# A change to a kernel

A Trainium2 kernel in raw Bass. Each change is traced through the code before it is run; then its result is given, and at the end why.

## The inputs

From the reference program:

~~~python
kernel_name = 'mk_adaln_ffn_d2_seqx_r4_91ae7b'
~~~

The reference program's inputs, by name, type and shape:

~~~text
x: float32 [32, 64, 1024]
cond_128: float32 [32, 128]
fside_S_0: float32 [64]
L0_cond_weight: float32 [64, 16, 9]
L0_cond_c_weight: float32 [64, 128]
L0_ffn_W: float32 [1024, 1024]
L0_ffn_b: float32 [1024]
L0_ffn_A: float32 [64, 1024]
L0_ffn_B: float32 [1024, 64]
L0_ffn_gate_w: float32 [4, 1024]
L0_ffn_gate_b: float32 [4]
L1_cond_W0: float32 [128, 128]
L1_cond_b0: float32 [128]
L1_cond_W1: float32 [128, 128]
L1_cond_b1: float32 [128]
L1_cond_W2: float32 [128, 8]
L1_cond_b2: float32 [8]
L1_cond_weight: float32 [8, 64, 64, 1]
L1_cond_bias_k: float32 [8, 64]
L1_ffn_W_base: float32 [1024, 1024]
L1_ffn_b_base: float32 [1024]
L1_ffn_W_router: float32 [8, 1024]
L1_ffn_b_router: float32 [8]
L1_ffn_lora_A: float32 [8, 1024, 16]
L1_ffn_lora_B: float32 [8, 16, 1024]
~~~

## The kernel

This version passes the check below. Parts that the changes do not touch are left out, as marked.

~~~python
from contextlib import ExitStack
import numpy as np
import concourse.bass as bass
from concourse import mybir
F32 = mybir.dt.float32
F32R = mybir.dt.float32r
ALU = mybir.AluOpType
ACT = mybir.ActivationFunctionType
AX_X = mybir.AxisListType.X
P = 128
NB, CH, D = 32, 64, 1024
TILES = NB * CH // P
PAIRS = TILES // 2
NCH = D // P
HK = NCH // 2
BANK = 512
GROUPS, TAPS, PAD = 4, 9, 4
GC = CH // GROUPS
POS = P // GC
QB = D // POS
QX = QB + 1
TOEP = 2 * POS + POS - 1
RANK = 64
RANKS = (8, 16, 32, 64)
HID0 = RANK + len(RANKS)
BIAS_HI, BIAS_LO = 64, 96
ROWS0 = BIAS_LO + 1
EXP, ER = 8, 16
HID1 = EXP * ER + EXP
W0COLS, W1COLS = D + HID0, D + HID1
FULL = 2
HALF = (432, 464)
PLAIN = (W0COLS - 2 * HALF[0], W1COLS - 2 * HALF[1])
REST = (D - 2 * HALF[0], D - 2 * HALF[1])
HMAX, PMAX = max(HALF), max(PLAIN)
# ... lines 36 to 39 left out
SLOTS = 7
P1, P2, P3, P4, P5, P6, P7 = range(7)
SUMS_AT = (T1, T3, T4, T2)
T_AT = {i: SUMS_AT.index(i) for i in SUMS_AT}
KMIX = 8
OQ = P // (2 * KMIX)
MIXES = CH // OQ
EMB = 128
WARM = 7
# ... lines 49 to 52 left out
PACK = PK_B0 + 2
RW_FS = 0
RW_GB = RW_FS + CH
RW_B2 = RW_GB + len(RANKS)
RW_RB = RW_B2 + KMIX
ROW = RW_RB + EXP
FR_C = ROW
FR_CW = FR_C + NB
FR_TAPS = FR_CW + CH
FRONT = FR_TAPS + GROUPS * 2 * P
AGG_PAIR, PREP_FIRST, PREP_LAST = 2, 3, 6
def layer(g):
    return g // PAIRS
def build(nc, x, xblk, front, wcat0, bcat0, bias0, wcat1, bcat1, b_base, pack, mixw, bias_k, out):
    x_t = x.rearrange("(t n) c h -> t (n c) h", n=2)
    out_t = out.rearrange("(t n) c h -> t (n c) h", n=2)
    def scratch(name, shape):
        return nc.dram_tensor(name, shape, F32, kind="Internal").ap()
# ... lines 71 to 75 left out
    with ExitStack() as ctx:
        def sb(name, shape, dt=F32):
            return ctx.enter_context(nc.sbuf_tensor(name, shape, dt))
        def bank(name):
            return ctx.enter_context(nc.psum_tensor(name, [P, BANK], F32))
        def sem(name):
            return ctx.enter_context(nc.semaphore(name))
        with (nc.sbuf_tensor("wb_raw", [P, SLOTS, HK, HMAX], F32) as wb_raw,
              nc.sbuf_tensor("wp_place", [P, NCH, 2, PMAX], F32) as wp_place,
              nc.sbuf_tensor("lb_place", [P, 2, D], F32) as lb_place):
# ... lines 86 to 91 left out
        with nc.sbuf_tensor("wb_rows", [P, SLOTS, HK, HMAX], F32) as wb_rows:
# ... lines 93 to 104 left out
        u_sb = sb("u_sb", [P, 2, P])
        ut_hi = sb("ut_hi", [P, 2, P], F32R)
        ut_lo = sb("ut_lo", [P, 2, P], F32R)
# ... lines 108 to 113 left out
        ident = sb("ident", [P, P])
# ... lines 115 to 127 left out
        kw = sb("kw", [P, 8])
# ... lines 129 to 132 left out
        with nc.sbuf_tensor("w_raw", [P, NCH, W0COLS], F32) as w_raw:
# ... lines 134 to 136 left out
        with nc.sbuf_tensor("praw", [P, 4, HMAX], F32) as praw:
            pass
        prep_lo = sb("prep_lo", [P, 4, HMAX], F32R)
        with nc.sbuf_tensor("kernels_sb", [P, TILES * P], F32) as kernels_sb:
# ... lines 141 to 145 left out
        b_m, b_u = bank("b_m"), bank("b_u")
# ... lines 147 to 169 left out
        uthi_done, uthi_second, utlo_done = sem("uthi_done"), sem("uthi_second"), sem("utlo_done")
# ... lines 171 to 185 left out
        gated, ut_done = sem("gated"), sem("ut_done")
# ... lines 187 to 196 left out
        LAST = 2 * PAIRS - 1
        GATE0, GATE1 = 7, 6
        N_CONSTS = 9 + EXP
        CONVS = 2 * TILES
        def hi(part):
            return part.bitcast(F32)
        def region(q):
            return q // 2, *((0, BANK) if q % 2 == 0 else (BANK, D))
        def slot_b(part, i, l):
            return part[:, i, :, 0:HALF[l]]
        def slot_weights(i, l):
            if l == 1 and i == T2:
                return prep_hi[:, :, :], prep_lo[:, :, :]
            return slot_b(wb_hi, i, l), slot_b(wb_lo, i, l)
        def rows(q, g, a, b):
            if g == PAIRS - 1 and q % 2 == 1:
                at = FR_TAPS + BANK * (q // 2) + a - BANK
                return first_in[:, at:at + b - a]
            return (xs_turn if g == PAIRS else xs)[q // 2][:, a:b]
        def raw_block(kc, i):
            h = HALF[0]
            return w_raw[:, kc + HK * (i // 2), h * (i % 2):h * (i % 2) + h]
        def prep_block(i):
            return praw[:, i, :]
        def slot_part(part, i, n):
            return part[:, i, HK // 2 * n:HK // 2 * (n + 1), 0:HALF[1]]
        def plain_part(part, n):
            return part[:, HK * n:HK * (n + 1), 0:PLAIN[1]]
        def rank_part(part, n):
            return part[:, D // 2 * n:D // 2 * (n + 1)]
        def wide(s):
            return b_p[s][:, 0:2 * PMAX].rearrange("p (v c) -> p v c", v=2)
        def made(g):
            return g - FULL + 1
        def a_free(eng, op, g):
            if 1 <= g <= FULL:
                eng.wait_ge(dense0_done, 2 * g - 1 + op // 2)
            elif g > FULL:
                if op == A11:
                    eng.wait_ge(p_done[P1], made(g - 1))
                if op == A12:
                    eng.wait_ge(p_done[P2], made(g - 1))
                if op == A21:
                    eng.wait_ge(pl_done, 2 * g)
                if op == A22:
                    eng.wait_ge(p_done[P4], made(g - 1))
        S_ORDER = (S1, S3, S2, S4)
        @block.sync
        def _(sp):
            def load_blocks(T):
                if T < TILES:
                    sp.dma_start(blk[T % 2][:, :], xblk[T]).then_inc(blk_loaded[T % 2], 16)
                elif T < 2 * TILES:
                    sp.dma_start(blk[T % 2][:, 0:D], x1_t[T - TILES]).then_inc(blk_loaded[T % 2], 16)
            def load_rows(g):
                if g <= LAST:
                    l = layer(g)
                    src = (ctx_d, aggb_d)[l].rearrange("(g n) c -> g (n c)", n=4)[g - PAIRS * l]
                    sp.dma_start(ctx_row[:, :, :].rearrange("p t c -> p (t c)"),
                                 src.partition_broadcast(P)).then_inc(ctx_loaded, 16)
            def load_agg(g):
                if PAIRS <= g <= LAST:
                    t = 2 * (g - PAIRS)
                    sp.dma_start(agg[:, :, :], agg_d[t:t + 2].rearrange("t p c -> p t c")).then_inc(agg_loaded, 16)
            def load_w(k):
                sp.dma_start(w_raw[:, k, :], wcat0[:, k, :]).then_inc(w_loaded[k], 16)
            def load_x(q, g):
                l = layer(g)
                s, a, b = region(q)
                sp.dma_start(rows(q, g, a, b), (x_t, x1_t)[l][2 * (g - PAIRS * l) + s][:, a:b]).then_inc(x_loaded[q], 16)
            def store_x(q, g):
                l = layer(g)
                s, a, b = region(q)
                sp.dma_start((x1_t, out_t)[l][2 * (g - PAIRS * l) + s][:, a:b], rows(q, g, a, b)).then_inc(x_stored[q], 16)
            def stored(q, g):
                sp.wait_ge(x_stored[q], 16 * (g + 1))
            half = FR_TAPS + GROUPS * P
# ... lines 274 to 328 left out
            for g in range(1, LAST + 1):
# ... lines 330 to 340 left out
                    if not turns:
                        stored(3, g - 1)
                        stored(1, g - 1)
                    if not turns and g != PAIRS:
                        load_x(3, g)
                        load_x(1, g)
                if g < LAST:
                    sp.wait_ge(mix_done, 2 * (2 * g + 2) + 2)
                    load_blocks(2 * g + 4)
                sp.wait_ge(fin11, g + 1)
                sp.wait_ge(finq[0], g + 1)
                store_x(0, g)
                stored(0, g)
                if g < LAST and not turns:
                    load_x(0, g + 1)
                if g < LAST:
                    sp.wait_ge(mix_done, 2 * (2 * g + 3) + 2)
                    load_blocks(2 * g + 5)
                    if g == PAIRS - 2:
                        load_x(3, g + 1)
                        load_x(1, g + 1)
                        sp.wait_ge(agg_stored, 16)
                    load_agg(g + 2)
                    sp.wait_ge(sum_done, 2 * (2 * g + 3) + 2)
                    load_rows(g + 2)
                if turns:
                    sp.wait_ge(p_done[P6], made(g))
                    for q in (0, 3, 1, 2):
                        load_x(q, g + 1)
                sp.wait_ge(fin21, g + 1)
                sp.wait_ge(finq[1], g + 1)
                store_x(2, g)
                stored(2, g)
                if g < LAST and not turns:
                    load_x(2, g + 1)
            sp.wait_ge(fin22, LAST + 1)
            store_x(3, LAST)
            sp.wait_ge(fin12, LAST + 1)
            store_x(1, LAST)
            for q in range(4):
                stored(q, LAST)
        @block.gpsimd
        def _(pool):
            pool.memset(ones[:, :], 1.0).then_inc(consts, 1)
            pool.memset(ident[:, :], 0.0).then_inc(consts, 1)
            pool.wait_ge(consts, 2)
            pool.affine_select(out=ident[:, :], in_=ident[:, :], compare_op=ALU.not_equal, fill=1.0, base=0,
# ... lines 388 to 396 left out
            pool.wait_ge(consts, N_CONSTS - 3)
            pool.memset(hi(ut_lo[RANK:P, :, :]), 0.0).then_inc(consts, 1)
            pool.wait_ge(consts, N_CONSTS - 2)
            pool.memset(hi(ut_lo[BIAS_HI:BIAS_HI + 1, :, :]), 1.0).then_inc(consts, 1)
            pool.wait_ge(consts, N_CONSTS - 1)
            pool.memset(hi(ut_lo[BIAS_LO:BIAS_LO + 1, :, :]), 1.0).then_inc(consts, 1)
            pool.wait_ge(consts, N_CONSTS)
            def sums(g):
# ... lines 405 to 409 left out
                pool.wait_ge(s_sum, n + 1)
                pool.tensor_tensor(mixed[:, A21, :, :], mixed[:, A11, :, :], mixed[:, A21, :, :], ALU.subtract).then_inc(s_sum, 1)
                pool.wait_ge(s_sum, n + 2)
                pool.tensor_tensor(mixed[:, A11, :, :], mixed[:, A22, :, :], mixed[:, A11, :, :], ALU.subtract).then_inc(s_sum, 1)
                pool.wait_ge(alo_done[A12], g + 1)
                pool.wait_ge(s_sum, n + 3)
                pool.tensor_tensor(mixed[:, A12, :, :], mixed[:, A12, :, :], mixed[:, A11, :, :], ALU.subtract).then_inc(s_sum, 1)
            def prep(g):
                n = 4 * (g - PREP_FIRST)
                pool.wait_ge(prep_raw, 32 * (g - PREP_FIRST + 1))
                pool.wait_ge(gated, 4 * (2 * g + 2))
                pool.tensor_tensor(prep_block(0), prep_block(1), prep_block(0), ALU.subtract).then_inc(prep_sum, 1)
                pool.tensor_tensor(prep_block(1), prep_block(3), prep_block(1), ALU.subtract).then_inc(prep_sum, 1)
                pool.wait_ge(prep_sum, n + 2)
                pool.tensor_tensor(prep_block(3), prep_block(3), prep_block(0), ALU.subtract).then_inc(prep_sum, 1)
                pool.wait_ge(prep_sum, n + 3)
                pool.tensor_tensor(prep_block(2), prep_block(2), prep_block(3), ALU.subtract).then_inc(prep_sum, 1)
            def add_base(q, g):
                if PAIRS <= g <= LAST:
                    s, a, b = region(q)
                    pool.wait_ge(x_loaded[q], 16 * (g + 1))
                    x_rows = rows(q, g, a, b)
                    pool.tensor_tensor(x_rows, x_rows, bbase[:, a:b], ALU.add).then_inc(x_biased[q], 1)
# ... lines 433 to 435 left out
            for g in range(FULL, LAST + 1):
                if PREP_FIRST <= g <= PREP_LAST:
                    prep(g)
                if g == PAIRS:
                    pool.wait_ge(s_bbase, 16)
                    pool.wait_ge(gated, 4 * (2 * g + 2))
                    for q in (0, 3, 1, 2):
                        add_base(q, g)
                else:
                    add_base(2, g)
                    if g > PAIRS:
                        pool.wait_ge(gated, 4 * (2 * g + 2))
                    add_base(3, g)
                    add_base(1, g)
# ... lines 450 to 454 left out
        def _(act):
            def split_w(k):
                i = (B11, B21)[k // HK]
                h = HALF[0]
                act.wait_ge(w_loaded[k], 16)
                act.copy(wb_hi[:, i:i + 2, k % HK, 0:h],
                         w_raw[:, k, 0:2 * h].rearrange("p (i c) -> p i c", i=2)).then_inc(whi_done, 1)
                act.copy(wp_hi[:, k, 0:PLAIN[0]], w_raw[:, k, 2 * h:]).then_inc(whi_done, 1)
            T_MADE = {T1: 1, T3: 2, T2: 3, T4: 4}
            def split_t(i, kc):
                act.wait_ge(t_sum, 4 * kc + T_MADE[i])
                act.copy(wb_hi[:, i, kc, 0:HALF[0]], raw_block(kc, T_AT[i])).then_inc(thi_done[i], 1)
            def gelu(m):
                act.wait_ge(mlp_mm, m + 1)
                act.activation(hg[:, m, :], b_m[:, NB * m:NB * m + NB], ACT.Gelu,
                               bias=pk[:, PK_B0 + m:PK_B0 + m + 1]).then_inc(mlp_h, 1)
            def split_a(op, g):
                T = 2 * g + op // 2
                if layer(g) == 0:
                    act.wait_ge(sum_done, 2 * T + 2)
                else:
                    act.wait_ge(sum_done, 2 * T + 1 + op % 2)
                a_free(act, op, g)
                act.copy(a_hi[:, op, :, :], mixed[:, op, :, :]).then_inc(ahi_done[op], 1)
            S_AT = {S1: A22, S2: A11, S3: A21, S4: A12}
            S_USER = {S1: P5, S2: P6, S3: P7, S4: P3}
            def split_s(i, g):
                act.wait_ge(s_sum, 4 * (g - FULL) + S_ORDER.index(i) + 1)
                if g > FULL:
                    act.wait_ge(p_done[S_USER[i]], made(g - 1))
                else:
                    for t in (T1, T2, T3, T4):
                        act.wait_ge(tlo_done[t], HK)
                act.copy(s_hi[:, i, :, :], mixed[:, S_AT[i], :, :]).then_inc(shi_done[i], 1)
            def split_ut(T):
                s, g = T % 2, T // 2
                act.wait_ge(ut_done, T + 1)
                if g > 0:
                    act.wait_ge((c12_done, c22_done)[s], g)
                act.copy(ut_hi[:, s, :], b_u[:, P * s:P * s + P]).then_inc(uthi_done, 1)
                if T < TILES:
                    act.copy(ut_lo[0:RANK, s, :], b_u[0:RANK, P * s:P * s + P]).then_inc(uthi_second, 1)
            def gate_exp(T):
                if T < TILES:
                    act.wait_ge(gate_max, T + 1)
                    act.activation(ex[:, :], sc[:, 0:4], ACT.Exp, bias=st[:, 0:1],
                                   accum_out=st[:, 1:2]).then_inc(exp_done, 1)
            def prep_load(g):
                if g > PREP_FIRST:
                    act.wait_ge(prep_stored, 32 * (g - PREP_FIRST))
                kc = g - PREP_FIRST
                for n in range(2):
                    act.dma_start(praw[:, 2 * n:2 * n + 2, :].rearrange("p b c -> p (b c)"),
                                  wcat1[:, kc + HK * n, 0:2 * HMAX]).then_inc(prep_raw, 16)
            PREP_MADE = (1, 2, 4, 3)
            def prep_split(b, g):
                n = g - PREP_FIRST
                act.wait_ge(prep_sum, 4 * n + PREP_MADE[b])
                if g == PREP_FIRST:
                    act.wait_ge(agg_stored, 16)
                else:
                    act.wait_ge(prep_stored, 32 * n)
                act.copy(prep_hi[:, b, :], prep_block(b)).then_inc(phi_done, 1)
            def prep_store(g):
                kc = g - PREP_FIRST
                act.wait_ge(plo_done, 4 * (kc + 1))
                n = 4 if g < PREP_LAST else SUMS_AT.index(T2)
                for dst, part in zip(ts_d, (prep_hi, prep_lo)):
                    act.dma_start(dst[0:n, :, kc, :].rearrange("s p c -> p s c"), hi(part[:, 0:n, :])).then_inc(prep_stored, 16)
            def place_kernels(half):
                act.wait_ge(agg_zero, 1)
                act.wait_ge(agg_mm, half + 1)
                src = b_m[:, :].rearrange("p (o t) -> p t o", t=TILES)
                dst = kernels_sb[:, :].rearrange("p (t n o) -> p t n o", t=TILES, n=2)
                for n in range(2):
                    rows_ = slice(CH * n, CH * n + CH)
                    act.copy(dst[rows_, :, n, CH // 2 * half:CH // 2 * (half + 1)], src[rows_]).then_inc(agg_read, 1)
            def load_slot(i, product):
                act.wait_ge(p_done[product], made(PAIRS - 1))
                if i in SUMS_AT:
                    act.wait_ge(prep_stored, 32 * (PREP_LAST - PREP_FIRST + 1))
                    for src, part in zip(ts_d, slot_weights(i, 1)):
                        act.dma_start(hi(part), src[SUMS_AT.index(i)]).then_inc(slot_loaded[i], 16)
                else:
                    first = HK * (i in (B21, B22))
                    at = HALF[1] * (i == B22)
                    act.dma_start(slot_b(wb_raw, i, 1), wcat1[:, first:first + HK, at:at + HALF[1]]).then_inc(slot_loaded[i], 16)
            def load_home():
                act.wait_ge(prep_stored, 32 * (PREP_LAST - PREP_FIRST + 1))
                for src, part in zip(ts_d, (prep_hi, prep_lo)):
                    act.dma_start(hi(part[:, 0:HK - 1, :]), src[SUMS_AT.index(T2)][:, 0:HK - 1, :]).then_inc(slot_loaded[T2], 16)
            def split_slot(i):
                act.wait_ge(slot_loaded[i], 16)
                for n in range(2):
                    act.copy(slot_part(wb_hi, i, n), slot_part(wb_raw, i, n)).then_inc(slot_hi[i], 1)
            def split_plain():
                act.wait_ge(wp_loaded, 16)
                for n in range(2):
                    act.copy(plain_part(wp_hi, n), plain_part(wp_raw, n)).then_inc(plain_hi, 1)
            def split_rank():
                act.wait_ge(lb_loaded, 16)
                for n in range(2):
                    act.copy(rank_part(lb_hi, n), rank_part(lb_raw, n)).then_inc(rank_hi, 1)
            act.dma_start(blk[0][:, 0:GROUPS * QX], xblk[0][:, 0:GROUPS * QX]).then_inc(s_sample[0], 16)
            act.dma_start(bk[:, :], bias_k).then_inc(s_mlp, 16)
            split_w(0)
            act.wait_ge(sum_done, 1)
            act.wait_ge(first_sum, 1)
            act.copy(a_hi[:, A11, 0, :], mixed[:, A11, 0, :]).then_inc(first_hi, 1)
            act.copy(a_hi[:, A11, 1:, :], mixed[:, A11, 1:, :]).then_inc(ahi_done[A11], 1)
            for k in range(1, 4):
                split_w(k)
# ... lines 567 to 571 left out
            act.wait_ge(s_lb, 16)
            act.copy(lb_hi[:, :], xs[1][:, :]).then_inc(lbhi_done, 1)
            act.wait_ge(s_bias0, 16)
            act.copy(lb_lo[BIAS_HI:ROWS0, :], bias_raw[BIAS_HI:ROWS0, :]).then_inc(lbhi_done, 1)
            act.wait_ge(consts, N_CONSTS)
            gate_exp(0)
# ... lines 578 to 608 left out
            for g in range(FULL, LAST + 1):
# ... lines 610 to 619 left out
                if g == PAIRS - 1:
                    act.wait_ge(pl_done, 2 * PAIRS)
                    act.dma_start(wp_raw[:, :, 0:PLAIN[1]], wcat1[:, :, 2 * HALF[1]:]).then_inc(wp_loaded, 16)
                gate_exp(2 * g + 1)
                if g == PAIRS - 1:
                    load_slot(B11, P1)
                if g == PAIRS:
                    act.wait_ge(c12_done, PAIRS)
                    act.wait_ge(c22_done, PAIRS)
                    act.dma_start(lb_raw[:, :], bcat1).then_inc(lb_loaded, 16)
                    load_slot(B22, P3)
                    load_slot(T3, P7)
                split_ut(2 * g)
                if g < LAST:
                    split_a(A11, g + 1)
                if prepares:
                    prep_split(0, g)
                    prep_split(1, g)
                if g == PAIRS - 1:
                    load_slot(B21, P2)
                if g == PAIRS:
                    split_rank()
                if g < LAST:
                    split_a(A12, g + 1)
                split_ut(2 * g + 1)
                if prepares:
                    prep_split(3, g)
                    prep_split(2, g)
                if g == PAIRS - 1:
                    split_plain()
                    load_slot(T4, P4)
                    split_slot(B11)
                    load_slot(T1, P5)
                    split_slot(B21)
                if g == PAIRS:
                    split_slot(B22)
                if prepares:
# ... lines 657 to 669 left out
        def _(dve):
            def split_w_main(k):
                i = (B11, B21)[k // HK]
                h = HALF[0]
                dve.wait_ge(whi_done, 2 * k + 1)
                dve.tensor_tensor(wb_lo[:, i:i + 2, k % HK, 0:h], w_raw[:, k, 0:2 * h].rearrange("p (i c) -> p i c", i=2),
                                  hi(wb_hi[:, i:i + 2, k % HK, 0:h]), ALU.subtract).then_inc(wlo_done, 1)
            def split_w_plain(k):
                dve.wait_ge(whi_done, 2 * k + 2)
                dve.tensor_tensor(wp_lo[:, k, 0:PLAIN[0]], w_raw[:, k, 2 * HALF[0]:],
                                  hi(wp_hi[:, k, 0:PLAIN[0]]), ALU.subtract).then_inc(wlo_done, 1)
            def split_w(k):
                split_w_main(k)
                split_w_plain(k)
            def split_t(i, kc):
                dve.wait_ge(thi_done[i], kc + 1)
                dve.tensor_tensor(wb_lo[:, i, kc, 0:HALF[0]], raw_block(kc, T_AT[i]), hi(wb_hi[:, i, kc, 0:HALF[0]]),
                                  ALU.subtract).then_inc(tlo_done[i], 1)
            def t_sums(kc):
                dve.tensor_tensor(raw_block(kc, 0), raw_block(kc, 1), raw_block(kc, 0), ALU.subtract).then_inc(t_sum, 1)
                dve.tensor_tensor(raw_block(kc, 1), raw_block(kc, 3), raw_block(kc, 1), ALU.subtract).then_inc(t_sum, 1)
                dve.wait_ge(t_sum, 4 * kc + 1)
                dve.tensor_tensor(raw_block(kc, 3), raw_block(kc, 3), raw_block(kc, 0), ALU.subtract).then_inc(t_sum, 1)
                dve.wait_ge(t_sum, 4 * kc + 3)
                dve.tensor_tensor(raw_block(kc, 2), raw_block(kc, 2), raw_block(kc, 3), ALU.subtract).then_inc(t_sum, 1)
            def first_sums():
                dve.tensor_tensor(mixed[:, A22, :, :], mixed[:, A21, :, :], mixed[:, A22, :, :], ALU.add).then_inc(s_sum, 1)
                dve.tensor_tensor(mixed[:, A21, :, :], mixed[:, A11, :, :], mixed[:, A21, :, :], ALU.subtract).then_inc(s_sum, 1)
                dve.wait_ge(s_sum, 1)
                dve.tensor_tensor(mixed[:, A11, :, :], mixed[:, A22, :, :], mixed[:, A11, :, :], ALU.subtract).then_inc(s_sum, 1)
                dve.wait_ge(s_sum, 3)
                dve.tensor_tensor(mixed[:, A12, :, :], mixed[:, A12, :, :], mixed[:, A11, :, :], ALU.subtract).then_inc(s_sum, 1)
            def prep_split(b, g):
                n = 4 * (g - PREP_FIRST)
                dve.wait_ge(phi_done, n + (1, 2, 4, 3)[b])
                dve.wait_ge(prep_sum, n + 4)
                dve.tensor_tensor(prep_lo[:, b, :], prep_block(b), hi(prep_hi[:, b, :]), ALU.subtract).then_inc(plo_done, 1)
            def split_slot(i, n):
                dve.wait_ge(slot_hi[i], n + 1)
                dve.tensor_tensor(slot_part(wb_lo, i, n), slot_part(wb_raw, i, n), hi(slot_part(wb_hi, i, n)),
                                  ALU.subtract).then_inc(slot_lo[i], 1)
            def split_plain():
                for n in range(2):
                    dve.wait_ge(plain_hi, n + 1)
                    dve.tensor_tensor(plain_part(wp_lo, n), plain_part(wp_raw, n), hi(plain_part(wp_hi, n)),
                                      ALU.subtract).then_inc(plain_lo, 1)
            def split_rank():
                for n in range(2):
                    dve.wait_ge(rank_hi, n + 1)
                    dve.tensor_tensor(rank_part(lb_lo, n), rank_part(lb_raw, n), hi(rank_part(lb_hi, n)),
                                      ALU.subtract).then_inc(rank_lo, 1)
            def mix_bank(T, n):
                if T < 2:
                    return (b_m, b_w)[n]
                if T < 2 * FULL + 2:
                    return ((b_m, b_x), (b_y, b_m))[T % 2][n]
                return ((b_m, b_y), (b_m, b_z))[T % 2][n]
            def sum_mix(T, n):
                s, g = T % 2, T // 2
                if 1 <= g <= FULL:
                    dve.wait_ge(alo_done[2 * s], g)
                    dve.wait_ge(alo_done[2 * s + 1], g)
                elif g > FULL:
                    for i in ((S2, S4), (S1, S3))[s]:
                        dve.wait_ge(slo_done[i], made(g - 1))
                if g > 0:
                    dve.wait_ge(ctx_loaded, 16 * g)
                dve.wait_ge(mix_done, 2 * T + n + 1)
                src = mix_bank(T, n)
                if T < TILES:
                    row = ctx_row[:, s:s + 1, CH * n:CH * n + CH].to_broadcast([P, POS, CH])
                    dst = mixed[:, 2 * s:2 * s + 2, :, CH * n:CH * n + CH].rearrange("p q a c -> p (q a) c")
                    dve.tensor_tensor(dst, src[:, :].rearrange("p (a c) -> p a c", c=CH), row, ALU.add).then_inc(sum_done, 1)
                else:
                    row = ctx_row[:, s:s + 1, :].to_broadcast([P, HK, P])
                    dve.tensor_tensor(mixed[:, 2 * s + n, :, :], src[:, :].rearrange("p (a c) -> p a c", c=P), row,
                                      ALU.add).then_inc(sum_done, 1)
            def split_a(op, g):
                dve.wait_ge(ahi_done[op], g + 1)
                dve.tensor_tensor(a_lo[:, op, :, :], mixed[:, op, :, :], hi(a_hi[:, op, :, :]),
                                  ALU.subtract).then_inc(alo_done[op], 1)
            S_AT = {S1: A22, S2: A11, S3: A21, S4: A12}
            def split_s(i, g):
                dve.wait_ge(shi_done[i], made(g))
                dve.tensor_tensor(s_lo[:, i, :, :], mixed[:, S_AT[i], :, :], hi(s_hi[:, i, :, :]),
                                  ALU.subtract).then_inc(slo_done[i], 1)
            def split_ut(T):
                s = T % 2
                src = b_u[:, P * s:P * s + P]
                dve.wait_ge(uthi_done, T + 1)
                if T < TILES:
                    dve.tensor_tensor(ut_hi[RANK:P, s, :], src[RANK:P, :], hi(ut_hi[RANK:P, s, :]),
                                      ALU.subtract).then_inc(utlo_done, 1)
                else:
                    dve.tensor_tensor(ut_lo[:, s, :], src, hi(ut_hi[:, s, :]), ALU.subtract).then_inc(utlo_done, 1)
            def hidden(T):
                l = layer(T // 2)
                both = wide(T % 2)[:, :, REST[l]:PLAIN[l]]
                dve.wait_ge(pl_done, T + 1)
                if T < 2 * FULL:
                    return both[:, 0, :]
                if T > 2 * FULL:
                    dve.wait_ge(gated, 4 * T)
                total = hid_sb[:, 0:PLAIN[l] - REST[l]]
                dve.tensor_reduce(total, both.rearrange("p v c -> p c v"), AX_X, ALU.add).then_inc(hid_done, 1)
                dve.wait_ge(hid_done, T - 2 * FULL + 1)
                return total
            def gate0(T):
                links = [0]
                def link(ins):
                    links[0] += 1
                    ins.then_inc(gate_op, 1)
                    dve.wait_ge(gate_op, GATE0 * T + links[0])
                s = T % 2
                hid = hidden(T)
                if T > 1:
                    dve.wait_ge(ut_done, T - 1)
                link(dve.tensor_tensor(sc[:, 0:4], hid[:, RANK:HID0], rw[:, RW_GB:RW_GB + 4], ALU.add))
                link(dve.tensor_tensor_scan(pm[:, 0:4], sc[:, 0:4], sc[:, 0:4], -3.4e38, ALU.max, ALU.max))
                dve.tensor_scalar(st[:, 0:1], pm[:, 3:4], -1.0, None, ALU.mult).then_inc(gate_max, 1)
                link(dve.tensor_scalar(keep[:, 1:4], pm[:, 0:3], pm[:, 3:4], None, ALU.is_lt))
                dve.wait_ge(exp_done, T + 1)
                link(dve.reciprocal(st[:, 2:3], st[:, 1:2]))
                link(dve.reciprocal(st[:, 3:4], st[:, 2:3]))
                link(dve.tensor_tensor(st[:, 4:5], st[:, 2:3], st[:, 3:4], ALU.mult))
                link(dve.tensor_scalar(kw[:, 0:4], keep[:, :], st[:, 4:5], None, ALU.mult))
                r0 = 0
                for j, r in enumerate(RANKS):
                    dve.tensor_scalar(u_sb[:, s, :].rearrange("p (d r) -> p d r", d=2)[:, :, r0:r],
                                      hid[:, r0:r].unsqueeze(1).to_broadcast([P, 2, r - r0]),
                                      kw[:, j:j + 1], None, ALU.mult).then_inc(gated, 1)
                    r0 = r
            def gate1(T):
                n0 = GATE0 * TILES + (T - TILES) * GATE1
                links = [0]
                def link(ins):
                    links[0] += 1
                    ins.then_inc(gate_op, 1)
                    dve.wait_ge(gate_op, n0 + links[0])
                s = T % 2
                hid = hidden(T)
                dve.wait_ge(ut_done, T - 1)
                link(dve.tensor_tensor(gs[:, 0, :], hid[:, P:HID1], rw[:, RW_RB:RW_RB + EXP], ALU.add))
                dve.nop(nofuse=True)
                link(dve.max(gs[:, 1, :], gs[:, 0, :]))
                link(dve.tensor_tensor_scan(gs[:, 2, :], ones[:, 0:EXP], gs[:, 1, :], -1.0, ALU.mult, ALU.add))
                link(dve.tensor_tensor(gs[:, 3, :], gs[:, 2, :], inv_k[:, :], ALU.mult))
                link(dve.tensor_reduce(st[:, 0:1], gs[:, 3, :], AX_X, ALU.max))
                link(dve.tensor_scalar(sc[:, :], gs[:, 0, :], st[:, 0:1], 0.0, ALU.subtract, ALU.max))
                dve.tensor_tensor(u_sb[:, s, :].rearrange("p (e r) -> p e r", r=ER),
                                  hid[:, 0:P].rearrange("p (e r) -> p e r", r=ER),
                                  sc[:, :].unsqueeze(2).to_broadcast([P, EXP, ER]), ALU.mult).then_inc(gated, 4)
            def gate(T):
                if T < TILES:
                    gate0(T)
                else:
                    gate1(T)
            def take(src, q, g, done, columns=None):
                l = layer(g)
                s, a, _ = region(q)
                n = columns or HALF[l]
                b = a + n
                if l == 0:
                    dve.wait_ge(x_loaded[q], 16 * (g + 1))
                else:
                    dve.wait_ge(x_biased[q], g - PAIRS + 1)
                x_rows = rows(q, g, a, b)
                dve.tensor_tensor(x_rows, src[:, 0:n], x_rows, ALU.add).then_inc(done, 1)
# ... lines 838 to 863 left out
            for t in range(2):
                dve.tensor_tensor(u_sb[:, t, :].rearrange("p (n c) -> p n c", c=CH),
                                  first_in[:, FR_CW:FR_CW + CH].unsqueeze(1).to_broadcast([P, 2, CH]),
                                  first_in[:, FR_C + 2 * t:FR_C + 2 * t + 2].unsqueeze(2).to_broadcast([P, 2, CH]),
                                  ALU.mult).then_inc(ctx_terms, 1)
            def first_rows(t):
                dve.wait_ge(ctx_mm, 2 * t + 1)
                dve.tensor_tensor(ctx_row[:, t, :].rearrange("p (n c) -> p n c", c=CH),
                                  b_z[:, P * (t + 1):P * (t + 2)].rearrange("p (n c) -> p n c", c=CH),
                                  rw[:, RW_FS:RW_FS + CH].unsqueeze(1).to_broadcast([P, 2, CH]), ALU.add).then_inc(ctx_sum, 1)
            def first_half(q):
                dve.wait_ge(mix_done, 2)
                dve.tensor_tensor(mixed[:, q, :, CH:P],
                                  mix_bank(0, 1)[:, 4 * CH * q:4 * CH * (q + 1)].rearrange("p (a c) -> p a c", c=CH),
                                  ctx_row[:, 0:1, CH:P].to_broadcast([P, HK, CH]),
                                  ALU.add).then_inc((first_sum, sum_done)[q], 1)
# ... lines 880 to 884 left out
            dve.wait_ge(first_hi, 1)
            dve.tensor_tensor(a_lo[:, A11, 0, :], mixed[:, A11, 0, :], hi(a_hi[:, A11, 0, :]), ALU.subtract).then_inc(first_lo, 1)
            dve.wait_ge(ahi_done[A11], 1)
            dve.tensor_tensor(a_lo[:, A11, 1:, :], mixed[:, A11, 1:, :], hi(a_hi[:, A11, 1:, :]),
                              ALU.subtract).then_inc(alo_done[A11], 1)
            for k in range(1, 4):
                split_w(k)
# ... lines 892 to 907 left out
            dve.wait_ge(lbhi_done, 1)
            dve.tensor_tensor(lb_lo[0:RANK, :], xs[1][0:RANK, :], hi(lb_hi[0:RANK, :]), ALU.subtract).then_inc(lblo_done, 1)
            dve.wait_ge(lbhi_done, 2)
            dve.tensor_tensor(lb_lo[BIAS_LO:ROWS0, :], bias_raw[BIAS_LO:ROWS0, :], hi(lb_lo[BIAS_LO:ROWS0, :]),
                              ALU.subtract).then_inc(bias_split, 1)
            dve.wait_ge(mlp_mm, 3)
            dve.tensor_tensor(att[:, 0, :], b_m[0:NB, 2 * NB:2 * NB + KMIX], rw[0:NB, RW_B2:RW_B2 + KMIX],
# ... lines 915 to 917 left out
            dve.wait_ge(att_op, 2)
            dve.tensor_scalar(stat[:, 1:2], stat[:, 0:1], -1.0, None, ALU.mult).then_inc(att_op, 1)
            dve.wait_ge(att_exp, 1)
            dve.reciprocal(stat[:, 3:4], stat[:, 2:3]).then_inc(att_op, 1)
            dve.wait_ge(att_op, 4)
            dve.tensor_scalar(att_rep[:, :, :], att[:, 1, :].unsqueeze(1).to_broadcast([NB, 2 * OQ, KMIX]),
                              stat[:, 3:4], None, ALU.mult).then_inc(att_op, 1)
            dve.wait_ge(att_t, 1)
            dve.tensor_copy(att_all[:, :], b_m[:, P:P + NB]).then_inc(att_copied, 1)
            split_ut(0)
            dve.wait_ge(att_copied, 1)
            for n in range(2):
                rows_ = slice(CH * n, CH * n + CH)
                dve.tensor_tensor(att_diag[rows_, :, :],
                                  diag[rows_, OQ * n:OQ * n + OQ].unsqueeze(2).to_broadcast([CH, OQ, TILES]),
                                  att_all[rows_, :].rearrange("p (t n) -> p n t", n=2)[:, n:n + 1, :].to_broadcast([CH, OQ, TILES]),
                                  ALU.mult).then_inc(att_diag_done, 1)
            def finish_first(s, g):
                dve.wait_ge((c11_done, c21_done)[s], g + 1)
                dve.wait_ge(finq[s], g + 1)
                take((b_x, b_z)[s], 2 * s, g, (fin11, fin21)[s], BANK)
            def finish_second(s, g):
                dve.wait_ge((c12_done, c22_done)[s], g + 1)
                dve.wait_ge(finq[s], g + 1)
                take((b_y, b_w)[s], 2 * s + 1, g, (fin12, fin22)[s], BANK)
            def finish(s, g):
                take_plain(s, g)
                finish_first(s, g)
                finish_second(s, g)
            finish(0, 0)
            dve.wait_ge(aggb_mm, 1)
            dve.tensor_copy(aggb_sb[:, :], b_m[0:NB, 2 * P:2 * P + CH]).then_inc(aggb_copied, 1)
            gate0(1)
            sum_mix(2, 0)
            sum_mix(2, 1)
            split_a(A11, 1)
            split_a(A12, 1)
            sum_mix(3, 0)
            split_ut(1)
            sum_mix(3, 1)
            split_a(A21, 1)
            split_a(A22, 1)
            finish(1, 0)
            t_sums(0)
            t_sums(1)
            for i in (T1, T2, T4):
                split_t(i, 0)
            t_sums(2)
            for i in (T1, T2, T4):
                split_t(i, 1)
            gate0(2)
# ... lines 969 to 988 left out
            first_sums()
            finish_second(1, 1)
            def take_first(g):
                dve.wait_ge(p_done[P1], made(g))
                take(b_x, 0, g, took_p1)
            for g in range(FULL, LAST + 1):
                gate(2 * g)
                if g > FULL:
                    split_s(S2, g)
                    split_s(S4, g)
                gate(2 * g + 1)
                if g == FULL:
                    split_ut(2 * g)
                    for i in S_ORDER:
                        split_s(i, g)
                if g != PAIRS:
                    take_first(g)
                if g == PAIRS - 1:
                    split_ut(2 * g)
                if g < LAST:
                    sum_mix(2 * g + 2, 0)
                if g not in (FULL, PAIRS - 1):
                    split_ut(2 * g)
                if g < LAST:
                    sum_mix(2 * g + 2, 1)
                if g == PAIRS:
                    take_first(g)
                    split_rank()
                if g < LAST:
                    split_a(A11, g + 1)
                    split_a(A12, g + 1)
                split_ut(2 * g + 1)
                if PREP_FIRST <= g <= PREP_LAST:
                    for b in (0, 1, 3, 2):
                        prep_split(b, g)
                if g == PAIRS - 1:
                    split_plain()
                if g == PAIRS:
                    split_slot(B22, 0)
                dve.wait_ge(p_done[P5], made(g))
                take(b_y, 3, g, took_p5)
                dve.wait_ge(c11_done, g + 1)
                dve.wait_ge(took_p1, made(g))
                take(b_z, 0, g, fin11, BANK)
# ... lines 1033 to 1077 left out
        def _(pe):
# ... lines 1079 to 1094 left out
            def mix_half(T, b, dst_bank):
                s = T % 2
                pe.wait_ge(blk_loaded[s], 16 * (T // 2) + 16)
                pe.wait_ge(agg_loaded, 16 * (T // 2 - PAIRS) + 16)
                for c in range(HK):
                    k = HK * b + c
                    ins = pe.matmul(dst_bank[:, c * P:(c + 1) * P], blk[s][:, k * P:(k + 1) * P], agg[:, s, :],
                                    start=True, stop=True)
                ins.then_inc(mix_done, 1)
            def mixture(T, n, dst_bank):
                if T < TILES:
                    conv_half(T, n, dst_bank)
                else:
                    mix_half(T, n, dst_bank)
            def plain(T):
# ... lines 1110 to 1124 left out
                ins.then_inc(pl_done, 1)
            def product(g, n, dst_bank, x_hi, x_lo, i, first=True, between=None):
                l = layer(g)
                if g == PAIRS:
# ... lines 1129 to 1143 left out
            def product_a(g, n, dst_bank, op, i, first=True):
                product(g, n, dst_bank, a_hi[:, op, :, :], a_lo[:, op, :, :], i, first)
            def product_s(g, n, dst_bank, op, i, first=True, between=None):
                pe.wait_ge(slo_done[op], made(g))
                product(g, n, dst_bank, s_hi[:, op, :, :], s_lo[:, op, :, :], i, first, between)
            def turn_u(T):
                s = T % 2
                pe.wait_ge(gated, 4 * T + 4)
                if T > 0:
                    pe.wait_ge(utlo_done, T)
                    pe.wait_ge(uthi_second, min(T, TILES))
                pe.transpose(b_u[:, P * s:P * s + P], u_sb[:, s, :], ident[:, :]).then_inc(ut_done, 1)
            def lora(T, dst_bank, a, b, done):
                s = T % 2
                dst = dst_bank[:, 0:b - a]
                pe.wait_ge(utlo_done, T + 1)
                if T < TILES:
                    pe.matmul(dst, ut_hi[:, s, :], lb_hi[:, a:b], start=False, stop=False, skip_group_check=True)
                    pe.wait_ge(uthi_second, T + 1)
                    ins = pe.matmul(dst, ut_lo[0:ROWS0, s, :], lb_lo[0:ROWS0, a:b], start=False, stop=True,
                                    skip_group_check=True)
                else:
                    pe.matmul(dst, ut_hi[:, s, :], lb_hi[:, a:b], start=False, stop=False, skip_group_check=True)
                    pe.matmul(dst, ut_hi[:, s, :], lb_lo[:, a:b], start=False, stop=False, skip_group_check=True)
                    ins = pe.matmul(dst, ut_lo[:, s, :], lb_hi[:, a:b], start=False, stop=True, skip_group_check=True)
                ins.then_inc(done, 1)
            def mlp(m, rhs):
                w = pk[:, PK_W0 + EMB * m:PK_W0 + EMB * (m + 1)]
                pe.matmul(b_m[:, NB * m:NB * m + NB], w, rhs, start=True, stop=True).then_inc(mlp_mm, 1)
            def keep_warm(count):
                for _ in range(count):
                    pe.matmul(b_y[:, 0:P], ones[:, :], ones[:, :], start=True, stop=True)
# ... lines 1176 to 1215 left out
            def rank0(T):
                s = T % 2
                banks = (first, second)[s]
                lora(T, banks[1], 0, BANK, (c11_done, c21_done)[s])
                lora(T, banks[2], BANK, D, (c12_done, c22_done)[s])
            def network(step):
# ... lines 1222 to 1231 left out
                if step == 4:
                    pe.wait_ge(consts, 3)
                    pe.wait_ge(att_op, 5)
                    pe.transpose(b_m[:, P:P + NB], att_rep[:, :, :].rearrange("b o k -> b (o k)"),
                                 ident[0:NB, 0:NB]).then_inc(att_t, 1)
            def second_tile(g):
                t1, t2 = 2 * g, 2 * g + 1
# ... lines 1239 to 1265 left out
                turn_u(t2)
                pe.wait_ge(sum_done, 2 * (t1 + 2) + 1)
                conv_half(t2 + 2, 1, b_m)
                rank0(t2)
            pe.wait_ge(consts, 1)
            keep_warm(WARM)
            def first_rows(t):
                pe.wait_ge(ctx_terms, t + 1)
                pe.matmul(b_z[:, P * (t + 1):P * (t + 2)], ones[:, :], u_sb[:, t, :], start=True,
                          stop=True).then_inc(ctx_mm, 1)
# ... lines 1276 to 1299 left out
            def aggregate(half):
                pe.wait_ge(s_mixw, 16)
                pe.wait_ge(att_diag_done, 2)
                for m in range(MIXES // 2):
                    ins = pe.matmul(b_m[:, m * P:(m + 1) * P], mixw_sb[:, MIXES // 2 * half + m, :],
                                    att_diag[:, :, :].rearrange("p o t -> p (o t)"), start=True, stop=True)
                ins.then_inc(agg_mm, 1)
            for g in range(FULL, LAST + 1):
# ... lines 1308 to 1310 left out
                if g == AGG_PAIR:
                    pe.wait_ge(sum_done, 2 * (t2 + 1))
                    aggregate(0)
                if g == FULL:
                    pe.wait_ge(sum_done, 4 * FULL + 2)
                else:
                    pe.wait_ge(fin22, g)
                product_a(g, P1, b_x, A11, B11)
                if g == AGG_PAIR:
                    pe.wait_ge(agg_read, 2)
                if g == AGG_PAIR + 1:
                    pe.wait_ge(agg_read, 4)
                if g < LAST:
                    pe.wait_ge(sum_done, 2 * (t2 + 1))
                    mixture(t1 + 2, 0, b_m)
                turn_u(t1)
                pe.wait_ge(sum_done, 2 * (t2 + 1))
                if g == FULL:
                    pe.wait_ge(fin21, g)
                product_a(g, P2, b_z, A12, B21)
                pe.wait_ge(fin12, g)
                if g < LAST:
                    mixture(t1 + 2, 1, b_y)
                    turn_u(t2)
                if g == FULL:
                    pe.wait_ge(tlo_done[T4], HK)
                    pe.wait_ge(fin22, g)
                else:
                    pe.wait_ge(took_w, made(g - 1))
                product_a(g, P4, b_w, A22, T4)
                if g == LAST:
                    turn_u(t2)
                if g == FULL:
                    pe.wait_ge(tlo_done[T1], HK)
                if g < LAST:
                    pe.wait_ge(sum_done, 2 * (t1 + 2) + 2)
                product_s(g, P5, b_y, S1, T1)
                if g == PAIRS:
# ... lines 1349 to 1360 left out
                if g == AGG_PAIR:
                    pe.wait_ge(sum_done, 2 * (t2 + 2) + 1)
                    aggregate(1)
                if g == FULL:
# ... lines 1365 to 1368 left out
                def rank22():
                    pe.wait_ge(fin21, g + 1)
                    lora(t2, b_x, BANK, D, c22_done)
# ... lines 1372 to 1377 left out
_OUT = (NB, CH, D)
def _layout(inp):
# ... lines 1380 to 1388 left out
    def halves_first(w, h):
        return np.concatenate([w[0:h], w[BANK:BANK + h], w[h:BANK], w[BANK + h:]])
# ... lines 1391 to 1400 left out
    front = np.concatenate([np.tile(rows, (P, 1)), a["cond_128"].T, a["L0_cond_c_weight"].T,
# ... lines 1402 to 1409 left out
def kernel(**inputs):
    import concourse.bacc as bacc
    from concourse.bass_utils import run_bass_kernel_spmd
    nc = bacc.Bacc("TRN2", target_bir_lowering=False, num_devices=1, dynamic_dma_scratch_size=1024)
    arrays, aps = {}, {}
    for name, a in _layout(inputs).items():
        a = np.ascontiguousarray(a)
        arrays[f"in_{name}"] = a
        aps[name] = nc.dram_tensor(f"in_{name}", a.shape, mybir.dt.from_np(a.dtype), kind="ExternalInput").ap()
    out = nc.dram_tensor("out_dram", _OUT, F32, kind="ExternalOutput").ap()
    build(nc, out=out, **aps)
    return run_bass_kernel_spmd(nc, [arrays], core_ids=[0]).results[0]["out_dram"]
~~~

## The check

Each version is built for the chip and then run in the instruction-level simulator with its race detector on. The run must end, and the outputs must be finite and agree with the reference within bounds. A version can fail by a data race, a semaphore race, a deadlock, NaN or inf, wrong values, a read of memory that it has not written, or a refusal by the build. The simulator fills memory that was never written with NaN and refuses most reads of bytes that still belong to an earlier tile.

## Change 1, to the kernel above

~~~diff
--- before.py
+++ after.py
@@ -226,6 +226,10 @@
             return part[:, D // 2 * n:D // 2 * (n + 1)]
         def wide(s):
             return b_p[s][:, 0:2 * PMAX].rearrange("p (v c) -> p v c", v=2)
+        def together(T):
+            return 2 * FULL <= T < TILES
+        def turned_rows(s):
+            return slice(RANK * s, RANK * (s + 1))
         def made(g):
             return g - FULL + 1
         def a_free(eng, op, g):
@@ -350,8 +354,8 @@
                 sp.wait_ge(fin11, g + 1)
                 sp.wait_ge(finq[0], g + 1)
                 store_x(0, g)
-                stored(0, g)
                 if g < LAST and not turns:
+                    stored(0, g)
                     load_x(0, g + 1)
                 if g < LAST:
                     sp.wait_ge(mix_done, 2 * (2 * g + 3) + 2)
@@ -365,13 +369,15 @@
                     load_rows(g + 2)
                 if turns:
                     sp.wait_ge(p_done[P6], made(g))
-                    for q in (0, 3, 1, 2):
+                    for q in (0, 3, 1):
                         load_x(q, g + 1)
                 sp.wait_ge(fin21, g + 1)
                 sp.wait_ge(finq[1], g + 1)
+                if turns:
+                    load_x(2, g + 1)
                 store_x(2, g)
-                stored(2, g)
                 if g < LAST and not turns:
+                    stored(2, g)
                     load_x(2, g + 1)
             sp.wait_ge(fin22, LAST + 1)
             store_x(3, LAST)
@@ -491,6 +497,11 @@
                 act.wait_ge(ut_done, T + 1)
                 if g > 0:
                     act.wait_ge((c12_done, c22_done)[s], g)
+                if together(T):
+                    rows_ = turned_rows(s)
+                    act.copy(ut_hi[rows_, s, :], b_u[rows_, 0:P]).then_inc(uthi_done, 1)
+                    act.copy(ut_lo[0:RANK, s, :], b_u[rows_, 0:P]).then_inc(uthi_second, 1)
+                    return
                 act.copy(ut_hi[:, s, :], b_u[:, P * s:P * s + P]).then_inc(uthi_done, 1)
                 if T < TILES:
                     act.copy(ut_lo[0:RANK, s, :], b_u[0:RANK, P * s:P * s + P]).then_inc(uthi_second, 1)
@@ -629,7 +640,8 @@
                     act.dma_start(lb_raw[:, :], bcat1).then_inc(lb_loaded, 16)
                     load_slot(B22, P3)
                     load_slot(T3, P7)
-                split_ut(2 * g)
+                if not together(2 * g):
+                    split_ut(2 * g)
                 if g < LAST:
                     split_a(A11, g + 1)
                 if prepares:
@@ -641,6 +653,8 @@
                     split_rank()
                 if g < LAST:
                     split_a(A12, g + 1)
+                if together(2 * g):
+                    split_ut(2 * g)
                 split_ut(2 * g + 1)
                 if prepares:
                     prep_split(3, g)
@@ -757,7 +771,12 @@
                 s = T % 2
                 src = b_u[:, P * s:P * s + P]
                 dve.wait_ge(uthi_done, T + 1)
-                if T < TILES:
+                if together(T):
+                    rows_ = turned_rows(s)
+                    dve.wait_ge(uthi_second, T + 1)
+                    dve.tensor_tensor(ut_hi[turned_rows(1 - s), s, :], b_u[rows_, 0:P], hi(ut_hi[rows_, s, :]),
+                                      ALU.subtract).then_inc(utlo_done, 1)
+                elif T < TILES:
                     dve.tensor_tensor(ut_hi[RANK:P, s, :], src[RANK:P, :], hi(ut_hi[RANK:P, s, :]),
                                       ALU.subtract).then_inc(utlo_done, 1)
                 else:
@@ -782,7 +801,9 @@
                     dve.wait_ge(gate_op, GATE0 * T + links[0])
                 s = T % 2
                 hid = hidden(T)
-                if T > 1:
+                if together(T):
+                    dve.wait_ge(ut_done, T - s)
+                elif T > 1:
                     dve.wait_ge(ut_done, T - 1)
                 link(dve.tensor_tensor(sc[:, 0:4], hid[:, RANK:HID0], rw[:, RW_GB:RW_GB + 4], ALU.add))
                 link(dve.tensor_tensor_scan(pm[:, 0:4], sc[:, 0:4], sc[:, 0:4], -3.4e38, ALU.max, ALU.max))
@@ -795,9 +816,13 @@
                 link(dve.tensor_scalar(kw[:, 0:4], keep[:, :], st[:, 4:5], None, ALU.mult))
                 r0 = 0
                 for j, r in enumerate(RANKS):
-                    dve.tensor_scalar(u_sb[:, s, :].rearrange("p (d r) -> p d r", d=2)[:, :, r0:r],
-                                      hid[:, r0:r].unsqueeze(1).to_broadcast([P, 2, r - r0]),
-                                      kw[:, j:j + 1], None, ALU.mult).then_inc(gated, 1)
+                    if together(T):
+                        dve.tensor_scalar(u_sb[:, 0, RANK * s + r0:RANK * s + r], hid[:, r0:r],
+                                          kw[:, j:j + 1], None, ALU.mult).then_inc(gated, 1)
+                    else:
+                        dve.tensor_scalar(u_sb[:, s, :].rearrange("p (d r) -> p d r", d=2)[:, :, r0:r],
+                                          hid[:, r0:r].unsqueeze(1).to_broadcast([P, 2, r - r0]),
+                                          kw[:, j:j + 1], None, ALU.mult).then_inc(gated, 1)
                     r0 = r
             def gate1(T):
                 n0 = GATE0 * TILES + (T - TILES) * GATE1
@@ -952,8 +977,8 @@
             sum_mix(2, 1)
             split_a(A11, 1)
             split_a(A12, 1)
+            split_ut(1)
             sum_mix(3, 0)
-            split_ut(1)
             sum_mix(3, 1)
             split_a(A21, 1)
             split_a(A22, 1)
@@ -998,16 +1023,13 @@
                     split_s(S4, g)
                 gate(2 * g + 1)
                 if g == FULL:
-                    split_ut(2 * g)
                     for i in S_ORDER:
                         split_s(i, g)
                 if g != PAIRS:
                     take_first(g)
-                if g == PAIRS - 1:
-                    split_ut(2 * g)
                 if g < LAST:
                     sum_mix(2 * g + 2, 0)
-                if g not in (FULL, PAIRS - 1):
+                if not together(2 * g):
                     split_ut(2 * g)
                 if g < LAST:
                     sum_mix(2 * g + 2, 1)
@@ -1017,6 +1039,8 @@
                 if g < LAST:
                     split_a(A11, g + 1)
                     split_a(A12, g + 1)
+                if together(2 * g):
+                    split_ut(2 * g)
                 split_ut(2 * g + 1)
                 if PREP_FIRST <= g <= PREP_LAST:
                     for b in (0, 1, 3, 2):
@@ -1153,6 +1177,11 @@
                     pe.wait_ge(utlo_done, T)
                     pe.wait_ge(uthi_second, min(T, TILES))
                 pe.transpose(b_u[:, P * s:P * s + P], u_sb[:, s, :], ident[:, :]).then_inc(ut_done, 1)
+            def turn_pair(g):
+                pe.wait_ge(gated, 4 * (2 * g + 2))
+                pe.wait_ge(utlo_done, 2 * g)
+                pe.wait_ge(uthi_second, 2 * g)
+                pe.transpose(b_u[:, 0:P], u_sb[:, 0, :], ident[:, :]).then_inc(ut_done, 2)
             def lora(T, dst_bank, a, b, done):
                 s = T % 2
                 dst = dst_bank[:, 0:b - a]
@@ -1323,7 +1352,8 @@
                 if g < LAST:
                     pe.wait_ge(sum_done, 2 * (t2 + 1))
                     mixture(t1 + 2, 0, b_m)
-                turn_u(t1)
+                if not together(t1):
+                    turn_u(t1)
                 pe.wait_ge(sum_done, 2 * (t2 + 1))
                 if g == FULL:
                     pe.wait_ge(fin21, g)
@@ -1331,7 +1361,10 @@
                 pe.wait_ge(fin12, g)
                 if g < LAST:
                     mixture(t1 + 2, 1, b_y)
-                    turn_u(t2)
+                    if together(t1):
+                        turn_pair(g)
+                    else:
+                        turn_u(t2)
                 if g == FULL:
                     pe.wait_ge(tlo_done[T4], HK)
                     pe.wait_ge(fin22, g)
~~~

### Trace

1. The hunks in order. (a) Helpers `together(T)` (4 <= T < 16, pairs g = 2..7) and `turned_rows(s)` (rows 0:64 or 64:128). (b) sync: `stored(0,g)` and `stored(2,g)` run only under `g < LAST and not turns`; the turning `load_x(2,g+1)` moves behind `fin21` and `finq[1]`. (c) ACT `split_ut`: copies of b_u[rows_, 0:P] into `ut_hi` and `ut_lo`; the call for 2g moves behind `split_a(A12,g+1)`. (d) DVE `split_ut`: the remainder goes to the opposite half of `ut_hi`. (e) `gate0`: new `ut_done` value, and both tiles write `u_sb[:,0,:]`. (f) DVE order: `split_ut(1)` goes before `sum_mix(3,0)`, and `split_ut(2g)` goes behind `split_a(A12,g+1)`. (g) PE: `turn_pair(g)` adds 2 to `ut_done` and replaces two `turn_u` calls.

2. Values of the packed transpose. For T=4, r0..r goes to u_sb columns 0..63, and for T=5 to columns 64..127. RANKS give widths 8, 8, 16 and 32, so all 128 columns are written before the transpose. Rows 0:64 of b_u then hold tile 4 and rows 64:128 hold tile 5, which matches `turned_rows`.

3. Does the flipped order for s=1 change the product? Then `ut_hi[64:128]` holds the high part and `ut_hi[0:64]` the remainder, both against `lb_hi`. The old code put the same u in both halves, high rows against lb_hi[0:64] and remainder rows against lb_hi[64:128]. That sum is the full u product only if the two halves of lb_hi are equal, so the swap keeps it. `ut_lo[0:64]` still holds the high part against lb_lo[0:64], and the bias rows 64 and 96 are untouched.

4. Legality. The ACT copy reads PSUM from partition 64 and writes SBUF from partition 0, with 64 partitions. Each is one operand with its own start address, and the partitions come from dim 0. The DVE op has one PSUM input and one SBUF input, both starting at `rows_`. The output starts in the other half. It has no two SBUF tensor inputs in different quadrants, so the hang rule on the Trainium skill's VectorE page does not apply. Input, output and dtypes are of the kind used before.

5. `ut_done` counts. Tiles 0..3 give 4, pair 2 gives 6, and pair 7 gives 16. ACT waits for 5 and 6 at g=2, both met by 6. `gate0(4)` and `gate0(5)` wait for 4: the transposes of tiles 2 and 3 are over. `gate0(6)` and `gate0(7)` wait for 6, so pair 2 has read `u_sb[:,0,:]`. `gate1(16)` waits for 15, met only by 16, hence after pair 7. `gate1(17)` waits for 16 and writes slot 1. T=5 does not wait for its own pair, so no cycle forms.

6. `gated` for pair 2: `wait_ge(gated, 24)` is six tiles times 4, thus both halves. For g=7 it is 64, and layer 1 adds 4 per tile after that. The last DVE writes to u_sb are covered. For `kw` and `hid_sb`, `hidden(T)` waits `gated` 4*T from T=5; T=4 is covered by `ut_done` 4, which follows tile 3's gates.

7. Bank b_u. PE writes it at pair g after `utlo_done` 2g and `uthi_second` 2g, so all earlier reads by DVE and ACT are over. At turn_u(16) the waits are 16 and 16. Can ACT reading tile 5 collide with DVE reading tile 4? ACT reads partitions 64:128 and DVE 0:64. The Trainium skill's PSUM page says different quadrants of one bank may be accessed together. Within one tile both would now read the same quadrants, since ACT's second copy reads `rows_`. The new `dve.wait_ge(uthi_second, T + 1)` closes that.

8. Reuse of `ut_hi` and `ut_lo`. ACT waits `c12_done` or `c22_done` >= g, which is the second lora of tile T-2, before either copy. DVE writes the other half after `uthi_done`, so it inherits that order. PE's lora waits `utlo_done` T+1 and `uthi_second` T+1. The two remainder ops of a pair increment `utlo_done` in DVE order.

9. Deadlock from the later `split_ut(2g)`? Before it DVE needs `p_done[P1]`, `mix_done` for both halves of tile 2g+2, and `ahi_done` for A11 and A12. ACT needs `sum_done` and `p_done` of P1 and P2. On PE, P1, mixture 0, P2 and mixture 1 all precede `turn_pair(g)`. P2 and the mixtures wait for earlier sums or `fin12` of g. Nothing there needs tile 2g's lora.

10. ACT's `prep_split(0,g)` now precedes `split_ut(2g)`. PREP_FIRST is 3 and AGG_PAIR is 2, so `agg_stored` is wanted only at g=3, after PE's `aggregate(1)` in g=2. Pool's `prep(g)` wants `gated` 4*(2g+2), which DVE gives before any `split_ut`. At g=7, `load_slot(B21, P2)` wants P2, before the pair. The store of agg itself is in lines left out, but the same wait stood ahead of `split_ut(2g+1)`; only tile 2g's split is newly behind it.

11. `split_ut(1)` before `sum_mix(3,0)`: DVE now needs `turn_u(1)` before `sum_done` reaches 7. PE's printed tail is `turn_u(t2)`, then a wait for `sum_done` 2*(0+2)+1 = 5. ACT's printed layer-0 `split_a` waits use even values, and a wait for 8 ahead of ACT's split of tile 1 would already have locked the old order. Lines 1239 to 1265 and 578 to 608 are left out, so a hidden wait for 7 ahead of the turn remains a small residue.

12. Stores. The line defining `turns` is left out; its use with `load_x(q, g+1)` into `xs_turn` (chosen at g == PAIRS) points to g=7. There `store_x(0,7)` reads xs[0] while load_x(0,8) writes xs_turn[0]. The next write of xs[0][:,0:512] is load_x(0,9), after `stored(0,8)` = 144. Only nine stores have been issued, so 144 needs every increment of stores 7 and 8. The same holds for q=2. x1 tiles 14 and 15 are read from g=13 on, behind those waits. At g=15, the closing `for q in range(4): stored(q, LAST)` waits 256.

13. The delayed `load_x(2,8)`: does `fin21` 8 need it? That take is of g=7 with `x_loaded[2]` 128, already issued. Pool takes q=2 last at g=8, so it is only later. Placing it after `fin21` also keeps its increment away from DVE's wait for 128. Whether a buffer left out shares bytes with xs after g=7 cannot be settled from the printed lines.

14. Weighing. No printed line gives a fault. The riskiest new access is DVE's read of b_u[rows_, 0:P] beside ACT's second copy of the same rows, closed by `dve.wait_ge(uthi_second, T + 1)`. The residue is hidden order around tile 1 and hidden aliasing with xs. The forecast is a pass.

Verdict before the run: it passes the check (chance of passing: 84 in 100).

### Result

The version passed the check. It also gave the right result on a Trainium2 chip.

## Why change 1 passed

A near version failed with a semaphore race:

~~~text
SemaphoreRace: SP (I-272) increments semaphore 124:x_loaded2 from 128 to 144 and is not ordered after DVE (I-2646)'s wait for it >= 128, which can be met by SP (I-253) (incremented it to 128) and also by this update: on hardware the wait may pass after either.
~~~

From that version to this one:

~~~diff
--- before.py
+++ after.py
@@ -370,8 +370,10 @@
                 if turns:
                     sp.wait_ge(p_done[P6], made(g))
-                    for q in (0, 3, 1, 2):
+                    for q in (0, 3, 1):
                         load_x(q, g + 1)
                 sp.wait_ge(fin21, g + 1)
                 sp.wait_ge(finq[1], g + 1)
+                if turns:
+                    load_x(2, g + 1)
                 store_x(2, g)
                 if g < LAST and not turns:
~~~

The easiest place to break is the turning load of region 2. In pair g = 7, DVE's layer-0 `take` waits for `x_loaded[2]` >= 16 * (7 + 1) = 128. `load_x(2, g + 1)` raises the same semaphore from 128 to 144.

The version keeps them ordered with `sp.wait_ge(fin21, g + 1)` and `sp.wait_ge(finq[1], g + 1)` ahead of `if turns: load_x(2, g + 1)`. The line that raises `fin21` to 8 is left out (the printed loop of pairs from FULL on does not call `finish_first`), but by its name and use it is DVE's final `take` of region 2 in pair 7, and every such `take` stands behind its own wait for 128. The later reader is Pool's `add_base(2, 8)`, waiting for 144.

The near version issued the load inside `for q in (0, 3, 1, 2)`, behind `p_done[P6]` and SP's earlier waits, but ahead of `fin21`. The message names exactly that pair: SP I-272 raising 128 to 144, and DVE I-2646's wait for 128. The rule comes from the message: an increment that could also meet a wait must be ordered after that wait or after the increments that the wait counted.

The original passing kernel had the same load order. What protected it is not settled by the printed lines. The change removed `stored(0, g)` from SP in the turning pair and moved ACT, DVE and PE work; one of these may have exposed the wait.

The trace in hindsight. The forecast was right. Step 13 decided the point that the near run tests: "Placing it after `fin21` also keeps its increment away from DVE's wait for 128". Recounted, 16 * 8 = 128 and the next load gives 144, as in the message. Step 14 nevertheless ranked the read of `b_u` as the riskiest access; the near run puts the semaphore order beside it.

Steps 9 to 13 rested in part on left-out lines. The pass settles the doubts of step 10 (the agg store), step 11 (a hidden wait around tile 1) and step 13 (hidden sharing with `xs`) for the checker. The chip's right result agrees, without proving every order.

To carry over. When a change removes SP waits or moves work around a prefetch, compare each load's increment with every earlier wait on the same semaphore, and require, before the load is issued, a signal raised after the last such wait or after the increments that it counted.
